# Fourier-layer tokenizer with channel normalization, MLP head, attention and experts

A Trainium2 kernel in raw Bass, and a series of changes to it. Each change is traced through the code, then its result is given.

The kernel sends 32 quads of four images through a stem, Fourier mixing layers and a head, and then runs attention and expert steps over the tokens. `quads` emits the same sequence of `body` calls on each engine; body n works on the front of quad visit n, counted over the stem, the layers and the head, while finishing visits n - 1 and n - 2. The tensor engine does the transforms, mixing and convolutions into PSUM, the scalar engine reads them and applies activations, and the vector engine forms sums of squares, normalizes and transposes. In the passing kernel gpsimd computes the reciprocal roots in `rsqrt_half`, reorders modes and builds the mixing weights, while sync moves data to and from DRAM. Ordering between engines, and between most dependent instructions on one engine, comes from counted semaphores such as `ss_done`, `norm_step`, `xout_done` and `w_added`.

## The inputs

The reference program's inputs, by name, type and shape:

~~~text
x: float32 [128, 64, 64, 3]
L0_tok_fc0_w: float32 [3, 32]
L0_tok_fc0_b: float32 [32]
L0_tok_ln0_g: float32 [32]
L0_tok_ln0_b: float32 [32]
L0_tok_w1r: float32 [4, 32, 32, 12, 12]
L0_tok_w1i: float32 [4, 32, 32, 12, 12]
L0_tok_w2r: float32 [4, 32, 32, 12, 12]
L0_tok_w2i: float32 [4, 32, 32, 12, 12]
L0_tok_conv_w: float32 [4, 32, 32]
L0_tok_conv_b: float32 [4, 32]
L0_tok_ln_g: float32 [4, 32]
L0_tok_ln_b: float32 [4, 32]
L0_tok_fc1_w: float32 [32, 128]
L0_tok_fc1_b: float32 [128]
L0_tok_fc2_w: float32 [128, 64]
L0_tok_fc2_b: float32 [64]
L0_tok_fc3_w: float32 [64, 1]
L0_tok_fc3_b: float32 [1]
L0_attn_Wq: float32 [64, 64]
L0_attn_bq: float32 [64]
L0_attn_Wk: float32 [64, 64]
L0_attn_bk: float32 [64]
L0_attn_Wv: float32 [64, 64]
L0_attn_bv: float32 [64]
L0_attn_Wo: float32 [64, 64]
L0_attn_bo: float32 [64]
L0_ffn_gamma: float32 [64]
L0_ffn_beta: float32 [64]
L0_ffn_Wr: float32 [64, 8]
L0_ffn_br: float32 [8]
L0_ffn_W1: float32 [8, 64, 128]
L0_ffn_b1: float32 [8, 128]
L0_ffn_W2: float32 [8, 128, 64]
L0_ffn_b2: float32 [8, 64]
~~~

## The kernel

This version passes the check below. Parts that the changes do not touch are left out, as marked.

~~~python
import concourse.bass as bass
from concourse import mybir
from contextlib import ExitStack
B, HH, WW, CH, LAYERS, M = 128, 64, 64, 32, 4, 12
QUADS = B // 4
KX = M + 1
MODES = KX * M
COMP = 4
EPS = 1e-5
F1, F2 = 128, 64
OCH = 4
ROUNDS = 2 * (CH // OCH)
PARTS = ((0, 4), (4, 3), (7, 3), (10, 3))
LOW_K = 7
RUN = KX * CH
D, E, H = 64, 8, 128
PAIRS = 8
STEPS = B // 2 // PAIRS
STORED = ("stem", "layer")
MIXED = ("layer", "head")
def vit_tower(nc, x, p, cst, out, scratch):
    f32, i32, f32r = mybir.dt.float32, mybir.dt.int32, mybir.dt.float32r
    ALU, ACT, AX = mybir.AluOpType, mybir.ActivationFunctionType, mybir.AxisListType
    xmodes, ymodes, hstore, tok, fc0_rows = scratch
    ctx = ExitStack()
    with ctx:
        def sb(name, shape, dt=f32):
            return ctx.enter_context(nc.sbuf_tensor(name, shape, dt))
        def sem(name):
            return ctx.enter_context(nc.semaphore(name))
# ... lines 31 to 51 left out
        with nc.sbuf_tensor("mix_room", [128, 5120], f32) as mix_room:
# ... lines 53 to 77 left out
        c_inh = sb("c_inh", [128, 64])
        c_sign = sb("c_sign", [128, 8])
        conv_bd = sb("conv_bd", [128, LAYERS, 128])
        conv_now = sb("conv_now", [128, 128])
        bias_row = sb("bias_row", [1, LAYERS * 32])
        bias_now = sb("bias_now", [1, 32])
        one_row = sb("one_row", [1, 32])
        g_all = sb("g_all", [128, 2, 5])
        g_now = sb("g_now", [128, 2])
        half_power = sb("half_power", [128, 64])
        fc1_w = sb("fc1_w", [128, F1])
        fc1_b = sb("fc1_b", [128, 1])
        fc2_w = sb("fc2_w", [128, F2])
        fc2_b = sb("fc2_b", [128, 1])
        fc3_w = sb("fc3_w", [128, 32])
        fc3_b = sb("fc3_b", [128, 1])
        def bank(name, shape=[128, 512]):
            return ctx.enter_context(nc.psum_tensor(name, shape, f32))
        ps_y, ps_t1, ps_t2 = bank("ps_y", [128, 2, 512]), bank("ps_t1"), bank("ps_t2")
        ps_s, ps_f = bank("ps_s", [128, 2, 512]), bank("ps_f", [128, 2, 512])
        ps = [ps_y[:, 0, :], ps_y[:, 1, :], ps_t1[:, :], ps_t2[:, :]]
        s = {n: sem(n) for n in (
            "const_in", "const_zero", "fc0_center", "fc0_copied", "fc0_stored", "fc0_placed", "conv_center", "conv_placed",
            "pads_zero", "fc1_shift", "x_loaded", "x_ready", "x_turned", "x_copied", "conv_ready", "g_ready", "bias_ready",
            "h_loaded0", "h_loaded1", "h_stored0", "h_stored1", "y_loaded", "xmodes_stored", "ymodes_stored",
            "y_done", "sq_done", "y_read", "ss_done", "var_done", "norm_step", "xhat_done", "t1_done", "act_done", "t2_done",
            "px_done", "f_done", "tw_done", "fw_done", "fw_read", "xout_done", "iw_done", "iw_read",
            "x_low", "x_high", "first_low", "first_high", "mix_done", "mix_sum", "mix_read", "w_raw", "w_zero", "w_scaled", "w_added",
            "xt_done", "fc1_done", "g1_done", "fc2_done", "g2_done", "fc3_done", "tok_done", "tok_stored0", "tok_stored1")}
        h_loaded = [s["h_loaded0"], s["h_loaded1"]]
        h_stored = [s["h_stored0"], s["h_stored1"]]
        tok_stored = [s["tok_stored0"], s["tok_stored1"]]
        x_half = [s["x_low"], s["x_high"]]
        x_first = [s["first_low"], s["first_high"]]
        primed = []
        def wait(eng, name, value):
            if isinstance(value, int) and value <= 0:
                return
            which = s[name] if isinstance(name, str) else name
            eng.wait_ge(which, value + sum(start for other, start in primed if other is which))
        def then(eng, name, value):
            wait(eng, name, value)
            if not isinstance(value, int):
                eng.nop(nofuse=True)
        def modes_wanted(half, seq, chunk, ph):
            return KX * (seq - 1) + (LOW_K if half == 0 else KX), 16 * (QUADS * ph + 8 * chunk + 8)
        def modes_part(half, chunk, c):
            m0, m1 = (0, LOW_K * M) if half == 0 else (LOW_K * M, MODES)
            src = xmodes[8 * chunk:8 * chunk + 8].rearrange("q (i c) (a m) -> a c (q i) m", i=4, a=COMP)
            dst = xm[half][32 * c:32 * c + 32, :, :]
            if c < 2:
                return [(dst, src[c][:, :, m0:m1])]
            return [(dst.rearrange("p (s i) m -> p i s m", i=2)[:, image],
                     src[c].rearrange("p (s i) m -> p i s m", i=2)[:, 1 - image, :, m0:m1]) for image in range(2)]
        def weight_views(slot, cols):
            dst = wslot[:, M:MODES, slot, cols].rearrange("p (k m) o -> p o k m", m=M)
            return dst, w2_raw[:, :, :].rearrange("p o (k m) -> p o k m", m=M)[:, :, ::-1, :]
        block = ctx.enter_context(nc.Block())
        LAST = QUADS * LAYERS
        def quads(eng, body, unroll=False):
            def rest(ph, kind, nxt):
                for base, slots in ((8, (0, 3)), (16, (1, 2))):
                    if unroll:
                        for q in range(base, base + 8):
                            body(QUADS * ph + q, q, kind, kind, kind, kind, ph, mixed=KX * 4 * ph, slots=slots)
                    else:
                        with eng.Fori(base, base + 8) as q:
                            body(QUADS * ph + q, q, kind, kind, kind, kind, ph, mixed=KX * 4 * ph, slots=slots)
                for q in range(24, 32):
                    chunk, part = (q - 24) // 4, q % 4
                    body(QUADS * ph + q, q, kind, kind, kind, nxt if q == 31 else kind, ph, part=part, chunk=chunk,
                         seq=4 * ph + chunk)
            def begin(ph, old, kind):
                for q in range(2):
                    body(QUADS * ph + q, q, kind, old if q == 0 else kind, old, kind, ph, part=q, chunk=2, seq=4 * ph - 2)
            def second(ph, kind):
                for q in range(2, 8):
                    chunk, part = 2 + q // 4, q % 4
                    body(QUADS * ph + q, q, kind, kind, kind, kind, ph, part=part, chunk=chunk, seq=4 * ph - 4 + chunk)
            body(0, 0, "stem", None, None, "stem", 0)
            body(1, 1, "stem", "stem", None, "stem", 0)
            body(2, 2, "stem", "stem", "stem", "stem", 0)
            with eng.Fori(3, 8) as q:
                body(q, q, "stem", "stem", "stem", "stem", 0)
            rest(0, "stem", "layer")
            begin(1, "stem", "layer")
            with eng.Fori(1, LAYERS - 1) as ph:
                second(ph, "layer")
                rest(ph, "layer", "layer")
                begin(ph + 1, "layer", "layer")
            second(LAYERS - 1, "layer")
            rest(LAYERS - 1, "layer", "head")
            begin(LAYERS, "layer", "head")
            second(LAYERS, "head")
            with eng.Fori(8, QUADS - 1) as q:
                body(LAST + q, q, "head", "head", "head", "head", LAYERS, mixed=KX * 4 * LAYERS)
            body(LAST + QUADS - 1, QUADS - 1, "head", "head", "head", None, LAYERS, mixed=KX * 4 * LAYERS)
            body(LAST + QUADS, QUADS, None, "head", "head", None, LAYERS, mixed=KX * 4 * LAYERS)
# ... lines 176 to 188 left out
        TOK = PAIRS * 128
# ... lines 190 to 221 left out
        DVE_STEPS = 70
        a_consts = []
        def attention_load(sp):
            lst = [(q_wt, p["attn_Wq"].rearrange("o i -> i o")), (k_wt, p["attn_Wk"].rearrange("o i -> i o")),
                   (v_wt, p["attn_Wv"].rearrange("o i -> i o")), (o_wt, p["attn_Wo"].rearrange("o i -> i o")),
                   (q_b, p["attn_bq"].unsqueeze(1)), (k_b, p["attn_bk"].unsqueeze(1)),
                   (v_b, p["attn_bv"].unsqueeze(0).to_broadcast([D, D])), (o_b, p["attn_bo"].unsqueeze(0).to_broadcast([128, D])),
                   (gamma, p["ffn_gamma"].unsqueeze(0).to_broadcast([128, D])),
                   (beta, p["ffn_beta"].unsqueeze(0).to_broadcast([128, D])),
                   (r_b, p["ffn_br"].unsqueeze(0).to_broadcast([128, E])), (lower, cst["lower"]),
                   (r_w, p["ffn_Wr"]), (e_w1, p["ffn_W1"].rearrange("e d h -> d e h")),
                   (e_w2, p["ffn_W2"].rearrange("e h d -> h e d")), (e_b1, p["ffn_b1"].rearrange("e h -> h e")),
                   (e_b2, p["ffn_b2"]), (pick, cst["pick"].rearrange("p (e h) -> p e h", e=E))]
            for dst, src in lst:
                sp.dma_start(dst, src, allow_slow_non_contiguous=True).then_inc(a["const"], 16)
            a_consts.append(16 * len(lst))
        def run_steps(eng, attention, experts):
# ... lines 239 to 261 left out
        def attention_pool(pool):
            wait(pool, "mix_done", KX * 4 * LAYERS)
            nc.gpsimd.memset(ones, 1.0).then_inc(a["ones"], 1)
        def y_of(odd, both):
            return ps_f if both and odd else ps_y
# ... lines 267 to 438 left out
        def attention_vector(dve, newton):
            v_ = nc.vector
            def groups(t, w=D):
                return t.rearrange("p (n d) -> p n d", d=w)
            def spread(t, w=D):
                return t.unsqueeze(2).to_broadcast([128, PAIRS, w])
# ... lines 445 to 461 left out
            def attention(it, both):
# ... lines 463 to 467 left out
                def norm(dst, src, t):
# ... lines 469 to 479 left out
                    c[0] += 12
                    dve.wait_ge(a["step"], it * DVE_STEPS + c[0])
                    return v_.tensor_tensor(groups(dst), groups(cen), spread(a_rs), ALU.mult)
                if both:
# ... lines 484 to 489 left out
                dve.wait_ge(a["v"], it + 1)
                v_.tensor_tensor(groups(v_tok), groups(s_flat[0:D, :]), row(v_b, D, 2 * PAIRS), ALU.add).then_inc(a["vc"], 1)
                if both:
                    experts(it - 1, 4, 5)
# ... lines 494 to 500 left out
                link(v_.reciprocal(a_rs, a_var))
                v_.tensor_tensor(groups(pnorm), groups(prob), spread(a_rs), ALU.mult).then_inc(a["pn"], 1)
                if both:
                    experts(it - 1, 5, 9)
# ... lines 505 to 513 left out
                link(v_.tensor_tensor(groups(feat), groups(nrm2), row(gamma), ALU.mult))
                v_.tensor_tensor(groups(feat), groups(feat), row(beta), ALU.add).then_inc(a["feat"], 1)
                if both:
                    add_sum(it - 1)
# ... lines 518 to 532 left out
                link(v_.reciprocal(a_rs, a_var))
                v_.tensor_tensor(groups(wfull, E), groups(wfull, E), spread(a_rs, E), ALU.mult).then_inc(a["w"], 1)
                wait(dve, a["stored"], 32 * it)
                link(v_.tensor_copy(o_tok, h_res))
                assert c[0] == DVE_STEPS, c[0]
            dve.wait_ge(a["const"], a_consts[0])
            dve.wait_ge(s["y_done"], 8 * QUADS * (LAYERS + 1))
            dve.wait_ge(s["fc1_done"], 2 * 8 * QUADS)
            v_.memset(w_hl.bitcast(f32), 0.0)
# ... lines 542 to 552 left out
        def _(sp):
# ... lines 554 to 574 left out
            for dst, src in plain:
                sp.dma_start(dst, src, allow_slow_non_contiguous=True).then_inc(s["const_in"], 16)
            sp.wait_ge(s["const_zero"], 1)
            for dst, src in placed:
                sp.dma_start(dst, src, allow_slow_non_contiguous=True).then_inc(s["const_in"], 16)
            consts.append(16 * len(plain + placed))
            def load_x(n):
                then(sp, "x_ready", n)
                for ip in range(2):
                    sp.dma_start(x_in[:, ip, :], x[bass.ds(4 * n + 2 * ip, 2)].rearrange("i h w c -> (i h) (w c)")
                                 ).then_inc(s["x_loaded"], 16)
# ... lines 586 to 600 left out
            def load_y(n, q, chunks):
# ... lines 602 to 605 left out
                for sx in range(2):
                    for i in range(2):
                        sp.dma_start(y_kt[64 * sx + 32 * i:64 * sx + 32 * i + 2 * M, :, :], src[sx][i]).then_inc(s["y_loaded"], 16)
            def store_h(n, q, j):
                then(sp, "act_done", 8 * n + 4 * j + 4)
                sp.dma_start(hstore[bass.ds(q, 1), :, j, :].rearrange("a p n -> (a p) n"), h_new[j]
                             ).then_inc(h_stored[j], 16)
            def store_modes(n, q):
                then(sp, "xout_done", n + 1)
                sp.dma_start(xmodes[bass.ds(q, 1)].rearrange("a p n -> (a p) n"),
                             x_out[:, :, :, :].rearrange("p a k m -> p (a k m)")).then_inc(s["xmodes_stored"], 16)
            def load_part(half, seq, chunk, ph):
                mixed, stored = modes_wanted(half, seq, chunk, ph)
                then(sp, "mix_done", mixed)
                then(sp, "xmodes_stored", stored)
                for c in range(COMP):
                    for dst, src in modes_part(half, chunk, c):
                        sp.dma_start(dst, src).then_inc(x_half[half], 16)
            def store_part(part, seq, chunk):
                k0, kn = PARTS[part]
                then(sp, "mix_read", KX * seq + k0 + kn)
                dst = ymodes[8 * chunk:8 * chunk + 8].rearrange("q p n -> (q p n)").rearrange(
                    "(i g t k o) -> t i g k o", i=32, g=3 * COMP, t=4, k=KX)
                for t in range(4):
                    sp.dma_start(dst[t][:, :, k0:k0 + kn, :].rearrange("i g k o -> i g (k o)"),
                                 y_st[32 * t:32 * t + 32, :, 0:kn, :].rearrange("p g k o -> p g (k o)")
                                 ).then_inc(s["ymodes_stored"], 16)
            def store_tok(n, q, j):
                then(sp, "tok_done", 4 * (n - LAST) + 2 * j + 2)
                for wh in range(2):
                    for pr in range(2):
                        r = 32 * (2 * wh + pr)
                        sp.dma_start(tok[bass.ds(4 * q + 2 * j, 2), 2 * pr:2 * pr + 2, 512 * wh:512 * wh + 512].rearrange("i r n -> r i n"),
                                     t_w[r:r + 2, j, :].rearrange("p (i n) -> p i n", i=2)).then_inc(tok_stored[j], 16)
            def body(n, q, front, back1, back2, nxt, ph, part=None, chunk=None, seq=None, mixed=0, slots=None):
                known = isinstance(q, int)
                q1, q2 = ((q - 1) % QUADS, (q - 2) % QUADS) if known else (q - 1, q - 2)
                source = ph if chunk in (0, 1) else ph - 1
                if front == "stem" and nxt == "stem":
                    load_x(n + 1)
                if front in MIXED:
                    load_h(n, q, 1, 8 * n)
                if back2 == "head":
                    store_tok(n - 2, q2, 1)
                if back1 in STORED:
                    store_h(n - 1, q1, 0)
                if nxt in MIXED:
                    if known and q == QUADS - 1:
                        load_y(n + 1, 0, 4 * ph + 1)
                        load_h(n + 1, 0, 0, 8 * n + 4)
                    else:
                        load_y(n + 1, q + 1, 4 * ph - 4 + (q + 1) // 8 + 1 if known else 4 * ph)
                        load_h(n + 1, q + 1, 0, 8 * n + 4)
                if back1 == "head":
                    store_tok(n - 1, q1, 0)
                if back1 in STORED:
                    store_h(n - 1, q1, 1)
                if back2 in STORED:
                    store_modes(n - 2, q2)
                if part is not None:
                    store_part(part, seq, chunk)
                    if part == 0 and chunk != 0:
                        load_part(1, seq, chunk, source)
                    if part == 2 and chunk != 3:
                        load_part(0, seq + 1, chunk + 1, source)
                if part == 3 and chunk == 3 and front == "head":
                    attention_load(sp)
            quads(sp, body)
            store_tok(LAST + QUADS - 1, QUADS - 1, 1)
            for j in range(2):
                wait(sp, tok_stored[j], 64 * QUADS)
            attention_sync(sp)
        @block.gpsimd
        def _(pool):
            for which, start in primed:
                pool.sem_inc(which, start)
            for t in (fc3_w[:, :], fc0_bd, conv_bd[:, :, :], y_kt[:, :, :]):
                nc.gpsimd.memset(t, 0.0)
            nc.gpsimd.memset(half_power[:, :], -0.5)
            nc.gpsimd.memset(one_row[:, :], 1.0)
            nc.gpsimd.memset(x_cur, 1.0).then_inc(s["const_zero"], 1)
            pool.wait_ge(s["const_in"], consts[0])
            def load_raw(l, rnd, slots):
                parts = "riir" if slots[0] == 0 else "irri"
                o0, done = rnd * OCH % CH, l * ROUNDS + rnd
                then(pool, "w_added", 2 * done)
                for c, part in enumerate(parts):
                    rows = slice(32 * c, 32 * c + 32)
                    for dst, src in ((w1_raw, p[f"tok_w1{part}"]), (w2_raw, p[f"tok_w2{part}"])):
                        pool.dma_start(dst[rows, :, :].rearrange("p o m -> p (o m)"),
                                       src[bass.ds(l, 1), :, o0:o0 + OCH].rearrange("l i o k m -> (l i) (o k m)")
                                       ).then_inc(s["w_raw"], 16)
                if rnd == 0:
                    then(pool, "mix_done", KX * 4 * l)
                    nc.gpsimd.memset(wslot[:, M * M:MODES, :, :], 0.0).then_inc(s["w_zero"], 1)
            def add_weights(l, rnd, slot, second):
                o0, done = rnd * OCH % CH, l * ROUNDS + rnd
                then(pool, "w_scaled", 3 * done + 2 + second)
                view, rev = weight_views(slot, slice(o0, o0 + OCH))
                nc.gpsimd.tensor_tensor(view, view, rev, ALU.add).then_inc(s["w_added"], 1)
            def load_first(ph, half, c):
                mixed, stored = modes_wanted(half, 4 * ph, 0, ph)
                then(pool, "mix_done", mixed)
                then(pool, "xmodes_stored", stored)
                for dst, src in modes_part(half, 0, c):
                    pool.dma_start(dst, src).then_inc(x_first[half], 16)
            def rsqrt_half(n, j):
                then(pool, "ss_done", 8 * n + 4 * j + 4)
                nc.gpsimd.tensor_scalar(var[:, :], ss[:, j, :], 1.0 / CH, EPS, ALU.mult, ALU.add).then_inc(s["var_done"], 1)
                then(pool, "var_done", 2 * n + j + 1)
                nc.gpsimd.tensor_tensor(rstd[:, j, :], var[:, :], half_power[:, :], ALU.pow).then_inc(s["norm_step"], 1)
            def order_x(m):
                wait(pool, "xmodes_stored", 16 * m)
                then(pool, "fw_read", m + 1)
                for sx in range(2):
                    src = fw_sb[:, RUN * sx:RUN * sx + RUN].rearrange("p (k r) -> p k r", r=32)[:, :, 0:2 * M]
                    last = nc.gpsimd.tensor_copy(x_out[:, 2 * sx:2 * sx + 2, :, :], src.rearrange("p k (a m) -> p a k m", a=2))
                last.then_inc(s["xout_done"], 1)
            def body(n, q, front, back1, back2, nxt, ph, part=None, chunk=None, seq=None, mixed=0, slots=None):
                if slots is not None:
                    load_raw(ph, q - 8, slots)
                    if q >= 16:
                        load_first(ph, (q - 16) // 4, q % 4)
                if front == "stem":
                    rsqrt_half(n, 0)
                if back2 in STORED:
                    order_x(n - 2)
                if front in MIXED:
                    rsqrt_half(n, 0)
                if slots is not None:
                    for second in range(2):
                        add_weights(ph, q - 8, slots[second], second)
                if front is not None:
                    rsqrt_half(n, 1)
            quads(pool, body, unroll=True)
            attention_pool(pool)
        @block.tensor
        def _(pe):
            mm = nc.tensor.matmul
            pe.wait_ge(s["const_in"], consts[0])
            pe.wait_ge(s["const_zero"], 1)
            mm(ps_t1[0:4, 0:32], fc0_t, c_center, start=True, stop=True).then_inc(s["fc0_center"], 1)
            mm(ps_y[:, 0, 0:1], fc1_w[0:32, :], g_all[0:32, 1, 4:5], start=True, stop=True).then_inc(s["fc1_shift"], 1)
            for g in range(4):
# ... lines 750 to 766 left out
            def lift(n, k):
                pair = 4 * n + k
                pe.wait_ge(s["x_copied"], n + 1)
                wait(pe, "y_read", 2 * pair)
                for wh in range(2):
                    r = slice(64 * wh, 64 * wh + 49)
                    mm(ps_y[:, wh, :], x_tr[r, 128 * k:128 * k + 128], fc0_bd[r, :], start=True, stop=True).then_inc(s["y_done"], 1)
            def inv_w(n, j, fw_count, tw_count, to):
                i = n - QUADS
# ... lines 776 to 784 left out
            def inv_h(n, k, both):
                j, i, odds = k // 2, n - QUADS, (0, 1) if both else (k % 2,)
                if k % 2 == 0:
                    wait(pe, "iw_read", 2 * i + j + 1)
                    wait(pe, h_loaded[j], 16 * i + 16)
                wait(pe, "y_read", 2 * (4 * n + k))
                for odd in odds:
                    for image in range(2):
# ... lines 793 to 797 left out
            def conv(k, wh, both):
                for b in range(4):
                    at = 512 * (2 * (k % 2) + wh) + 128 * b
                    last = mm(y_of(k % 2, both)[:, wh, 128 * b:128 * b + 128], h_in[k // 2][:, at:at + 128], conv_now[:, :],
                              start=False, stop=(b == 3))
                last.then_inc(s["y_done"], 1)
            def turn_out(unit, kind, k, wh, tok_before):
                wait(pe, "xhat_done", unit + 1)
                wait(pe, "act_done", unit if kind in STORED else 8 * LAST)
                if kind == "head":
                    wait(pe, "xt_done", unit - 8 * LAST)
                    wait(pe, "tok_done", tok_before)
                for b in range(4):
                    last = nc.tensor.transpose(ps_t1[:, 128 * b:128 * b + 128], y_sb[2 * k + wh][:, 128 * b:128 * b + 128], ident[:, :])
                last.then_inc(s["t1_done"], 1)
            def turn_back(unit, k, wh):
                wait(pe, "act_done", unit + 1)
                wait(pe, "px_done", unit)
                for b in range(4):
                    at = 512 * (2 * (k % 2) + wh) + 128 * b
                    last = nc.tensor.transpose(ps_t2[:, 128 * b:128 * b + 128], h_new[k // 2][:, at:at + 128], ident[:, :])
                last.then_inc(s["t2_done"], 1)
            def fwd_h(m, j, to, mixed, iw_count, fw_count, y_count):
                then(pe, "px_done", 8 * m + 4 * j + 4)
                then(pe, "tw_done", 2 * m + j)
# ... lines 823 to 833 left out
            def fwd_w(m, iw_count, g1_count):
# ... lines 835 to 845 left out
                last.then_inc(s["fw_done"], 1)
            def mix(part, chunk, seq, ph, k, count, tw_count, to, free):
                k0 = PARTS[part][0]
                if k == 0 and part == 0 and chunk == 0:
                    pe.wait_ge(s["w_added"], 2 * ROUNDS * (ph + 1))
                    pe.wait_ge(s["bias_ready"], ph + 1)
                if k == 0 and part in (0, 2):
                    if chunk == 0:
                        pe.wait_ge(x_first[part // 2], 96 * (ph + 1))
                    else:
                        pe.wait_ge(x_half[part // 2], 96 * (3 * (ph if chunk == 1 else ph - 1) + chunk))
                wait(pe, "tw_done", tw_count)
                wait(pe, "y_read" if to is ps_y else "g1_done", free)
                wait(pe, "mix_read", KX * seq + k0 + k)
                for b in range(count):
                    kx = k0 + k + b
                    half = 0 if kx < LOW_K else 1
                    for g in range(3):
                        for t in range(4):
                            mode = kx * M + 4 * g + t
                            y = to[32 * t:32 * t + 32, b, 0:3 * COMP * CH].rearrange("p (a g o) -> p g a o", a=COMP, g=3)
                            last = mm(y[:, g], xm[half][:, :, mode - half * LOW_K * M],
                                      wslot[:, mode, :, :], start=True, stop=(mode > 0))
                            if mode == 0:
                                mm(to[0:32, b, 0:32], one_row[:, :], bias_now[:, :], start=False, stop=True)
                    last.then_inc(s["mix_done"], 1)
            def fc1(v, wh, iw_count, mixed):
                pe.wait_ge(s["xt_done"], v + 1)
                wait(pe, "g1_done", 2 * v - 1)
                wait(pe, "tw_done", 2 * LAST)
                wait(pe, "iw_read", iw_count)
                wait(pe, "mix_read", mixed)
                for i in range(2):
                    r = slice(32 * i, 32 * i + 32)
# ... lines 880 to 969 left out
            def head_slot(n, k, pair, turned, front, back2, kind, nxt, mixed, visit):
                i, v, opening = n - QUADS, 2 * pair, isinstance(pair, int) and pair == 0
                if front is None:
                    iw_count = 2 * LAST
                else:
                    iw_count = 2 * i + (1 if k == 0 else 3 if k == 3 and nxt in MIXED else 2)
                iw_later = iw_count + (1 if (k == 0 and front in MIXED) or (k == 2 and nxt in MIXED) else 0)
                fw_head[0] = LAST if back2 not in STORED else (LAST - 1 if k < 1 else LAST)
                if k == 1 and back2 in STORED:
                    fwd_w(n - 2, 2 * i + 2, 4 * pair)
                fc1(v, 0, iw_count, mixed)
                if not opening:
                    fc2(v - 1, 1)
                    turn_out(turned - 1, "head", k, 1, pair - 1)
                if visit is not None:
                    mix(*visit, ps_f, 2 * v + 1)
                if (k == 0 and front in MIXED) or (k == 2 and nxt in MIXED):
                    pe.wait_ge(s["g1_done"], 2 * v + 1)
                    if k == 0:
                        inv_w(n, 1, 0, 0, ps_f)
                    else:
                        inv_w(n + 1, 0, 0, 0, ps_f)
                if front is not None:
                    inv_h(n, k, False)
                if not opening:
                    fc3(pair - 1, 2 * pair + 2)
                if front is not None:
                    conv(k, 0, False)
                fc2(v, 0)
                fc1(v + 1, 1, iw_later, mixed if visit is None else mixed + visit[5])
                if kind is not None:
                    turn_out(turned, kind, (k + 1) % 4, 0, pair)
                fc2(v, 1)
                if front is not None:
                    conv(k, 1, False)
                fc2(v + 1, 0)
# ... lines 1006 to 1011 left out
        def _(act):
# ... lines 1013 to 1040 left out
            def g1(v, half):
                act.wait_ge(s["fc1_done"], 2 * v + half + 1)
                wait(act, "fc2_done", 2 * v + half - 1)
                src = (ps_s if half else ps_f)[:, :, :].rearrange("p a n -> p (a n)")
                af(h_new[0][:, 1024 * half:1024 * half + 1024], src, ACT.Gelu, bias=fc1_b[:, :]).then_inc(s["g1_done"], 1)
            def g2(v, pair, wh, pr):
                act.wait_ge(s["fc2_done"], 2 * v + pr + 1)
                wait(act, "fc3_done", pair)
                af(gelu2[2 * wh + pr], ps_t2[:, :], ACT.Gelu, bias=fc2_b[:, :]).then_inc(s["g2_done"], 1)
            def sign_w1(l, rnd, o, slots):
                done = l * ROUNDS + rnd
                wait(act, "w_raw", 128 * done + 128)
# ... lines 1053 to 1056 left out
                last.then_inc(s["w_scaled"], 1)
            def sign_w2(l, rnd, slot, second):
                if second:
                    wait(act, "w_added", 2 * (l * ROUNDS + rnd) + 1)
                af(w2_raw[:, :, :], w2_raw[:, :, :], ACT.Copy, scale=c_sign[:, 4 + slot:5 + slot]).then_inc(s["w_scaled"], 1)
            def body(n, q, front, back1, back2, nxt, ph, part=None, chunk=None, seq=None, mixed=0, slots=None):
                starts = isinstance(q, int) and q == 0
                if starts and front in MIXED:
                    act.wait_ge(s["y_done"], 8 * n)
                    af(conv_now[:, :], conv_bd[:, bass.ds(ph - 1, 1), :].rearrange("p l o -> p (l o)"), ACT.Copy
                       ).then_inc(s["conv_ready"], 1)
                if part == 0 and chunk == 0:
                    wait(act, "mix_done", KX * seq)
                    af(bias_now[:, :], bias_row[:, bass.ds(32 * ph, 32)], ACT.Copy, scale=float(HH * WW)).then_inc(s["bias_ready"], 1)
                for k in range(4):
# ... lines 1072 to 1075 left out
                    if k == 3 and starts and front in STORED:
                        wait(act, "act_done", 8 * n)
                        af(g_now[:, :], g_all[:, :, bass.ds(ph, 1)].rearrange("p a l -> p (a l)"), ACT.Copy).then_inc(s["g_ready"], 1)
                        act.wait_ge(s["g_ready"], ph + 1)
                    if back1 == "head":
                        pair = 4 * (n - 1 - LAST) + k
                        v, opening = 2 * pair, isinstance(pair, int) and pair == 0
                        if opening:
                            for j in range(2):
                                act.wait_ge(h_stored[j], 16 * LAST)
                            act.wait_ge(s["t2_done"], 8 * LAST)
                        g1(v, 0)
                        if not opening:
# ... lines 1089 to 1138 left out
        def _(dve):
# ... lines 1140 to 1155 left out
            def groups(t):
                return t.rearrange("p (a c) -> p a c", c=32)
            def copy_x(n):
                dve.wait_ge(s["x_turned"], n + 1)
                wait(dve, "y_done", 8 * n)
                v_.tensor_copy(x_tr[0:113, :], ps_s[0:113, 0, :]).then_inc(s["x_copied"], 1)
            def turn_z(n, j, of):
                i = n - QUADS
                wait(dve, "iw_done", 2 * i + j + 1)
                dve.wait_ge(s["y_done"], 8 * (n - 1) + 4 * j + 4)
                v_.transpose(z_kx[j].rearrange("p (o w) -> p o w", w=32), flat(of).rearrange("p (k o) -> p o k", o=32)
                             ).then_inc(s["iw_read"], 1)
            def turn_w(m, j, of):
                wait(dve, "f_done", 2 * m + j + 1)
                wait(dve, "fw_done", m)
                v_.transpose(t_w[:, j, :].rearrange("p (c k) -> p c k", k=32), flat(of).rearrange("p (w c) -> p c w", c=32)
                             ).then_inc(s["tw_done"], 1)
            def turn_modes(m):
                wait(dve, "fw_done", m + 1)
                wait(dve, "xout_done", m)
                v_.transpose(fw_sb[:, :], ps_s[:, :, 0:RUN]).then_inc(s["fw_read"], 1)
            def normed(unit, half, k, wh):
                dve.wait_ge(s["y_read"], unit + 1)
                dve.wait_ge(s["norm_step"], half + 1)
                at = 16 * (2 * (k % 2) + wh)
                v_.tensor_tensor(groups(y_sb[2 * k + wh]), groups(y_sb[2 * k + wh]),
                                 rstd[:, k // 2, at:at + 16].unsqueeze(2).to_broadcast([128, 16, 32]), ALU.mult
                                 ).then_inc(s["xhat_done"], 1)
            def sums(unit, k, wh):
                dve.wait_ge(s["sq_done"], unit + 1)
                at = 16 * (2 * (k % 2) + wh)
                v_.tensor_reduce(ss[:, k // 2, at:at + 16], groups(y_sq[wh]), AX.X, ALU.add).then_inc(s["ss_done"], 1)
            def mix(part, seq, k, count, of):
                k0 = PARTS[part][0]
                for b in range(count):
                    at = KX * seq + k0 + k + b
                    dve.wait_ge(s["mix_done"], at + 1)
                    if k + b == 0:
                        wait(dve, "ymodes_stored", 64 * (4 * seq + part))
                    total = mix_sum[:, 12 * b:12 * b + 12]
                    y = groups(of[:, b, 0:3 * COMP * CH])
                    v_.tensor_reduce(total, y, AX.X, ALU.add).then_inc(s["mix_sum"], 1)
                    dve.wait_ge(s["mix_sum"], at + 1)
                    v_.scalar_tensor_tensor(y_st[:, :, k + b, :], total.unsqueeze(2).to_broadcast([128, 3 * COMP, CH]), -1.0 / CH, y, ALU.mult, ALU.add).then_inc(s["mix_read"], 1)
            def take_xt(unit, wh):
                v = unit - 8 * LAST
                dve.wait_ge(s["t1_done"], unit + 1)
                wait(dve, "fc1_done", 2 * v - 2)
                v_.tensor_copy(xt[wh], ps_t1[:, :]).then_inc(s["xt_done"], 1)
            def take_tok(pair, k, m):
                dve.wait_ge(s["fc3_done"], pair + 1)
                if k % 2 == 0:
                    wait(dve, tok_stored[k // 2], 64 * (m - LAST))
                    wait(dve, "fw_done", LAST)
                dst = tok_sb[:, k // 2, :, k % 2, :, :]
                if k % 2:
                    dst = dst[:, ::-1, :, :]
                v_.tensor_scalar(dst.rearrange("p i b h -> p b i h"), ps_t1[:, :].rearrange("p (b i h) -> p b i h", b=4, i=2),
                                 fc3_b[:, :], None, ALU.add).then_inc(s["tok_done"], 1)
            def body(n, q, front, back1, back2, nxt, ph, part=None, chunk=None, seq=None, mixed=0, slots=None):
                for k in range(4):
                    unit = 2 * (4 * n + k)
                    turned, kind = unit - 6, front if k == 3 else back1
                    fresh, (m, kn) = front if k >= 2 else back1, (n, k - 2) if k >= 2 else (n - 1, k + 2)
                    inner = back1 == "head"
                    visit = (part, seq, k - 1, 2 if k == 1 else PARTS[part][1] - 2) if part is not None and k % 2 == 1 else None
                    both = front in MIXED and not inner
                    if visit is not None and front == "stem":
                        mix(*visit, ps_f)
                    if inner:
                        head_slot(n, k, unit, turned, front, back2, kind, nxt, fresh, m, kn, visit)
                        continue
                    if not both:
                        if k == 0 and back2 in STORED:
                            turn_w(n - 2, 1, ps_f)
                        if k == 2 and back2 in STORED:
                            turn_modes(n - 2)
                        if k == 2 and back1 in STORED:
                            turn_w(n - 1, 0, ps_f)
                        if k == 3 and nxt in MIXED:
                            turn_z(n + 1, 0, ps_s)
                    for wh in range(2):
                        if kind == "head":
                            take_xt(turned + wh, wh)
                        if fresh is not None:
                            normed(2 * (4 * m + kn) + wh, 2 * m + kn // 2, kn, wh)
                        if wh == 0 and k == 3 and front == "stem" and nxt == "stem":
                            copy_x(n + 1)
                    if both:
                        if k == 0:
                            turn_w(n - 2, 1, ps_s)
                        if k == 1:
                            turn_z(n, 1, ps_s)
                        if k == 2:
                            turn_w(n - 1, 0, ps_s)
                        if k == 3 and nxt in MIXED:
                            turn_z(n + 1, 0, ps_s)
                        if visit is not None:
                            mix(*visit, ps_y)
                    if front is not None:
                        sums(unit, k, 0)
                        if k == 1 and both:
                            turn_modes(n - 2)
                        sums(unit + 1, k, 1)
            def head_slot(n, k, unit, turned, front, back2, kind, nxt, fresh, m, kn, visit):
                pair = 4 * (n - 1 - LAST) + k
                opening = isinstance(pair, int) and pair == 0
                if k == 0 and back2 in STORED:
                    turn_w(n - 2, 1, ps_f)
                if k == 1 and back2 in STORED:
                    turn_modes(n - 2)
                if not opening:
                    take_xt(turned - 1, 1)
                    if fresh is not None or k == 2:
                        late = 2 * (4 * n + k - 3)
                        normed(late + 1, 2 * n - 2 + (k + 1) // 2, (k + 1) % 4, 1)
                if visit is not None:
                    mix(*visit, ps_f)
                if k == 0 and front in MIXED:
                    turn_z(n, 1, ps_f)
                if k == 2 and nxt in MIXED:
                    turn_z(n + 1, 0, ps_f)
                if not opening:
                    take_tok(pair - 1, (k - 1) % 4, n - 1 if k else n - 2)
                if front is not None:
                    sums(unit, k, 0)
                if kind is not None:
                    take_xt(turned, 0)
                if fresh is not None:
                    normed(2 * (4 * m + kn), 2 * m + kn // 2, kn, 0)
                if front is not None:
                    sums(unit + 1, k, 1)
            def newton(eng, step, at, r, t, v):
                eng.wait_ge(step, at)
                v_.tensor_scalar(t.bitcast(i32), v.bitcast(i32), 1, None, ALU.logical_shift_right).then_inc(step, 1)
                eng.wait_ge(step, at + 1)
                v_.tensor_scalar(r.bitcast(i32), t.bitcast(i32), -1, 0x5F3759DF, ALU.mult, ALU.add).then_inc(step, 1)
                for i in range(3):
                    eng.wait_ge(step, at + 2 + 3 * i)
                    v_.tensor_tensor(t, r, r, ALU.mult).then_inc(step, 1)
                    eng.wait_ge(step, at + 3 + 3 * i)
                    v_.scalar_tensor_tensor(t, t, -0.5, v, ALU.mult, ALU.mult).then_inc(step, 1)
                    eng.wait_ge(step, at + 4 + 3 * i)
                    v_.scalar_tensor_tensor(r, t, 1.5, r, ALU.add, ALU.mult).then_inc(step, 1)
            copy_x(0)
            quads(dve, body)
# ... lines 1302 to 1335 left out
_PARAMS = ["tok_fc0_w", "tok_fc0_b", "tok_ln0_g", "tok_ln0_b", "tok_w1r", "tok_w1i", "tok_w2r", "tok_w2i", "tok_conv_w",
# ... lines 1337 to 1339 left out
def kernel(**inputs):
# ... lines 1341 to 1347 left out
    x = nc.dram_tensor("x_dram", arrays["x_dram"].shape, f32, kind="ExternalInput").ap()
    p, cst = {}, {}
    for name in _PARAMS:
        arr = _np.ascontiguousarray(inputs[f"L0_{name}"])
        arrays[f"in_{name}"] = arr
        p[name] = nc.dram_tensor(f"in_{name}", arr.shape, f32, kind="ExternalInput").ap()
    for name, arr in transform_tables().items():
        arrays[f"table_{name}"] = arr
        cst[name] = nc.dram_tensor(f"table_{name}", arr.shape, f32, kind="ExternalInput").ap()
    out = nc.dram_tensor("out_dram", (B, HH, WW), f32, kind="ExternalOutput").ap()
    scratch = [nc.dram_tensor(n, shape, f32, kind="Internal").ap() for n, shape in (
# ... lines 1359 to 1364 left out
~~~

## The check

Each version is built for the chip and then run in the instruction-level simulator with its race detector on. The run must end, and the outputs must be finite and agree with the reference within bounds. A version can fail by a data race (a PSUM bank conflict among them), a semaphore race, a deadlock, NaN or inf, wrong values, a read of memory that it has not written, or a refusal by the build. The simulator fills memory that was never written with NaN and refuses most reads of bytes that still belong to an earlier tile.

## Change 1, to the kernel above

~~~diff
--- before.py
+++ after.py
@@ -13,6 +13,7 @@
 PARTS = ((0, 4), (4, 3), (7, 3), (10, 3))
 LOW_K = 7
 RUN = KX * CH
+NEWTON = 9
 D, E, H = 64, 8, 128
 PAIRS = 8
 STEPS = B // 2 // PAIRS
@@ -726,17 +727,16 @@
                     load_raw(ph, q - 8, slots)
                     if q >= 16:
                         load_first(ph, (q - 16) // 4, q % 4)
-                if front == "stem":
+                if front is not None:
                     rsqrt_half(n, 0)
                 if back2 in STORED:
                     order_x(n - 2)
-                if front in MIXED:
-                    rsqrt_half(n, 0)
                 if slots is not None:
-                    for second in range(2):
-                        add_weights(ph, q - 8, slots[second], second)
+                    add_weights(ph, q - 8, slots[0], 0)
                 if front is not None:
                     rsqrt_half(n, 1)
+                if slots is not None:
+                    add_weights(ph, q - 8, slots[1], 1)
             quads(pool, body, unroll=True)
             attention_pool(pool)
         @block.tensor
~~~

The change adds the constant `NEWTON` and, in the gpsimd `body`, runs `rsqrt_half(n, 0)` ahead of `order_x(n - 2)` for every front and the second `add_weights` after `rsqrt_half(n, 1)`. Two things are to be checked: whether `ss_done` can reach `8 * n + 4` without `order_x(n - 2)` having run, and whether `ss_done` can reach `8 * n + 8` without the second `w_added` increment.

`sums` on the vector engine raises `ss_done` eight times per body, so `8 * n + 4` is reached by `sums(unit + 1, k, 1)` at `k == 1`. The order against `order_x` changes only for layer and head fronts. There `turn_modes(n - 2)` is issued before that reduction, and it waits for `xout_done` at n - 2, which `order_x(n - 3)` supplied in the previous gpsimd body. `order_x(n - 2)` raises `xout_done` to n - 1, the value that `store_modes(n - 2)` on sync and the next body's `turn_modes(n - 1)` wait for. On sync, body n - 1 issued `load_y` and the first `load_h` for n, and `load_h(n, q, 1, 8 * n)` already stands ahead of that store, so the first half does not depend on it.

The two adds of a round raise `w_added` to 2 * done + 1 and 2 * done + 2. `sign_w2` with `second` set needs the first value, and that add still precedes `rsqrt_half(n, 1)`. The second value is asked for by the next round's `load_raw`, in a later gpsimd body, and after 16 rounds by the tensor engine's `mix` at q = 24. The sums at k = 2 and 3 therefore complete. Each half still runs once, so `var_done` and `norm_step` keep their counts.

Verdict: it passes the check.

Result: the version passed the check.

## Change 2, to the kernel above

~~~diff
--- before.py
+++ after.py
@@ -13,6 +13,7 @@
 PARTS = ((0, 4), (4, 3), (7, 3), (10, 3))
 LOW_K = 7
 RUN = KX * CH
+NEWTON = 9
 D, E, H = 64, 8, 128
 PAIRS = 8
 STEPS = B // 2 // PAIRS
@@ -84,7 +85,6 @@
         one_row = sb("one_row", [1, 32])
         g_all = sb("g_all", [128, 2, 5])
         g_now = sb("g_now", [128, 2])
-        half_power = sb("half_power", [128, 64])
         fc1_w = sb("fc1_w", [128, F1])
         fc1_b = sb("fc1_b", [128, 1])
         fc2_w = sb("fc2_w", [128, F2])
@@ -681,7 +681,6 @@
                 pool.sem_inc(which, start)
             for t in (fc3_w[:, :], fc0_bd, conv_bd[:, :, :], y_kt[:, :, :]):
                 nc.gpsimd.memset(t, 0.0)
-            nc.gpsimd.memset(half_power[:, :], -0.5)
             nc.gpsimd.memset(one_row[:, :], 1.0)
             nc.gpsimd.memset(x_cur, 1.0).then_inc(s["const_zero"], 1)
             pool.wait_ge(s["const_in"], consts[0])
@@ -709,11 +708,6 @@
                 then(pool, "xmodes_stored", stored)
                 for dst, src in modes_part(half, 0, c):
                     pool.dma_start(dst, src).then_inc(x_first[half], 16)
-            def rsqrt_half(n, j):
-                then(pool, "ss_done", 8 * n + 4 * j + 4)
-                nc.gpsimd.tensor_scalar(var[:, :], ss[:, j, :], 1.0 / CH, EPS, ALU.mult, ALU.add).then_inc(s["var_done"], 1)
-                then(pool, "var_done", 2 * n + j + 1)
-                nc.gpsimd.tensor_tensor(rstd[:, j, :], var[:, :], half_power[:, :], ALU.pow).then_inc(s["norm_step"], 1)
             def order_x(m):
                 wait(pool, "xmodes_stored", 16 * m)
                 then(pool, "fw_read", m + 1)
@@ -726,17 +720,11 @@
                     load_raw(ph, q - 8, slots)
                     if q >= 16:
                         load_first(ph, (q - 16) // 4, q % 4)
-                if front == "stem":
-                    rsqrt_half(n, 0)
                 if back2 in STORED:
                     order_x(n - 2)
-                if front in MIXED:
-                    rsqrt_half(n, 0)
                 if slots is not None:
                     for second in range(2):
                         add_weights(ph, q - 8, slots[second], second)
-                if front is not None:
-                    rsqrt_half(n, 1)
             quads(pool, body, unroll=True)
             attention_pool(pool)
         @block.tensor
@@ -1176,7 +1164,7 @@
                 v_.transpose(fw_sb[:, :], ps_s[:, :, 0:RUN]).then_inc(s["fw_read"], 1)
             def normed(unit, half, k, wh):
                 dve.wait_ge(s["y_read"], unit + 1)
-                dve.wait_ge(s["norm_step"], half + 1)
+                dve.wait_ge(s["norm_step"], NEWTON * (half + 1))
                 at = 16 * (2 * (k % 2) + wh)
                 v_.tensor_tensor(groups(y_sb[2 * k + wh]), groups(y_sb[2 * k + wh]),
                                  rstd[:, k // 2, at:at + 16].unsqueeze(2).to_broadcast([128, 16, 32]), ALU.mult
@@ -1185,6 +1173,26 @@
                 dve.wait_ge(s["sq_done"], unit + 1)
                 at = 16 * (2 * (k % 2) + wh)
                 v_.tensor_reduce(ss[:, k // 2, at:at + 16], groups(y_sq[wh]), AX.X, ALU.add).then_inc(s["ss_done"], 1)
+            def rsqrt_half(n, j):
+                step, at, r, t, v = s["norm_step"], NEWTON * (2 * n + j), rstd[:, j, :], nt[:, :], var[:, :]
+                dve.wait_ge(s["ss_done"], 8 * n + 4 * j + 4)
+                v_.tensor_scalar(v, ss[:, j, :], 64.0 / 9.0 / CH, 64.0 / 9.0 * EPS, ALU.mult, ALU.add).then_inc(step, 1)
+                dve.wait_ge(step, at + 1)
+                v_.tensor_scalar(r.bitcast(i32), v.bitcast(i32), -0.5, float(0x5F3759DF), ALU.mult, ALU.add).then_inc(step, 1)
+                dve.wait_ge(step, at + 2)
+                v_.tensor_tensor(t, r, r, ALU.mult).then_inc(step, 1)
+                dve.wait_ge(step, at + 3)
+                v_.tensor_tensor(t, t, v, ALU.mult).then_inc(step, 1)
+                dve.wait_ge(step, at + 4)
+                v_.scalar_tensor_tensor(t, t, -10.0 / 3.0, t, ALU.add, ALU.mult).then_inc(step, 1)
+                dve.wait_ge(step, at + 5)
+                v_.scalar_tensor_tensor(r, t, 5.0, r, ALU.add, ALU.mult).then_inc(step, 1)
+                dve.wait_ge(step, at + 6)
+                v_.tensor_tensor(t, r, r, ALU.mult).then_inc(step, 1)
+                dve.wait_ge(step, at + 7)
+                v_.scalar_tensor_tensor(t, t, -4.5 / 64.0, v, ALU.mult, ALU.mult).then_inc(step, 1)
+                dve.wait_ge(step, at + 8)
+                v_.scalar_tensor_tensor(r, t, 1.5, r, ALU.add, ALU.mult).then_inc(step, 1)
             def mix(part, seq, k, count, of):
                 k0 = PARTS[part][0]
                 for b in range(count):
@@ -1257,6 +1265,8 @@
                         if k == 1 and both:
                             turn_modes(n - 2)
                         sums(unit + 1, k, 1)
+                    if k % 2 and front is not None:
+                        rsqrt_half(n, k // 2)
             def head_slot(n, k, unit, turned, front, back2, kind, nxt, fresh, m, kn, visit):
                 pair = 4 * (n - 1 - LAST) + k
                 opening = isinstance(pair, int) and pair == 0
@@ -1277,6 +1287,10 @@
                     turn_z(n + 1, 0, ps_f)
                 if not opening:
                     take_tok(pair - 1, (k - 1) % 4, n - 1 if k else n - 2)
+                    if k == 0:
+                        rsqrt_half(n - 1, 1)
+                    if k == 2 and front is not None:
+                        rsqrt_half(n, 0)
                 if front is not None:
                     sums(unit, k, 0)
                 if kind is not None:
~~~

The change moves `rsqrt_half` from gpsimd to the vector engine, replacing the `tensor_scalar` and `pow` with nine steps counted on `norm_step`, and drops `half_power`. Two things are to be checked: whether the bit-pattern seed and the 64/9-scaled polynomial steps leave `rstd` at the reciprocal root within bounds, and whether every half runs once, in order, before the `normed` that waits for `NEWTON * (half + 1)`, including in `head_slot`.

The first step stores v = 64/9 * (ss / CH + EPS), so the wanted root is (8/3) / sqrt(v). The seed is 0x5F3759DF minus half the bits of v. The Trainium skill's VectorE page says integer operands are converted to fp32; below 2^31 that spacing is at most 128, about 2e-5 relative, against the seed's own 3.4%. With u = v * r * r, steps three to six form r * (u * u - 10/3 * u + 5). This is 8/3 of the third-order step (3u² - 10u + 15) / 8, with error near 1e-4. Since -4.5/64 * v equals -0.5 * (ss / CH + EPS), the last three steps are a Newton step, leaving about 2e-8 before fp32 rounding.

Each half raises `norm_step` nine times. Plain bodies run half 2n after the sums of `k == 1` and half 2n + 1 after those of `k == 3`; `normed` uses them from k = 2 and from the next body's k = 0. In `head_slot`, `rsqrt_half(n - 1, 1)` at `k == 0` and `rsqrt_half(n, 0)` at `k == 2` stand above the first `normed` of their half. `opening` skips the former at n = LAST + 1, where plain body LAST already ran it.

Verdict: it passes the check.

Result: the version passed the check.

## Change 3, to the kernel above

~~~diff
--- before.py
+++ after.py
@@ -726,7 +726,7 @@
                     load_raw(ph, q - 8, slots)
                     if q >= 16:
                         load_first(ph, (q - 16) // 4, q % 4)
-                if front == "stem":
+                if front is not None:
                     rsqrt_half(n, 0)
                 if back2 in STORED:
                     order_x(n - 2)
~~~

The change widens the condition on the first `rsqrt_half(n, 0)` in the gpsimd `body` from `front == "stem"` to `front is not None`. Two things are to be checked: whether `ss_done` can reach `8 * n + 4` before `order_x(n - 2)` runs, and whether each half raises `var_done` and `norm_step` exactly once, as the counts in `rsqrt_half` and `normed` require.

For a layer front the vector engine issues `turn_modes(n - 2)` before `sums(unit + 1, k, 1)` at `k == 1`. That transpose waits for `xout_done` at n - 2, supplied by `order_x(n - 3)` one gpsimd body earlier. So `ss_done` can reach `8 * n + 4` while `order_x(n - 2)` is still queued, and the first place holds.

The `if front in MIXED:` call stays below `order_x`, so every layer or head body now runs `rsqrt_half(n, 0)` twice. The first is n = 32, from `begin(1, "stem", "layer")`. The first call's `pow` reads `var` and raises `norm_step`. The second call's `tensor_scalar` overwrites `var` after waiting for `ss_done` at 8 * 32 + 4, a count already met before that `pow` was issued. `order_x(30)` between them waits for `xmodes_stored` at 480, from the stores through sync's body 31, and for `fw_read` at 31, raised before that same count. The Trainium skill's GPSIMD page states that completion gates what waits on an instruction's semaphore and does not hold back the next Pool instruction, so the write of `var` is unordered against the read.

The extra increments are a second fault: the repeated `pow` lifts `norm_step` to 66 before `rsqrt_half(32, 1)` writes its half. It comes later, since the repeated `tensor_scalar` precedes that `pow`.

Verdict: it fails with a data race.

Result: the version failed with a data race.

~~~text
RaceCondition: Single-core race (core 0)
WRITE(big) without proper synchronization with prior op READ(big) which is Pool instruction #375, but this WRITE is only synchronized with Pool instructions through #374.
Prior Instruction I-3320 :  PL TensorTensor wait:S[var_done]>=65 out=[dt.float32@big_set+15488:[[19968, 128], [1, 64]]] in=[dt.float32@big_set+15616:[[19968, 128], [1, 64]], dt.float32@half_power_set:[[64, 128], [1, 64]]] op=AluOpType.pow  update:S[norm_step]++1
[cut]
~~~

## Change 4, on top of change 2

~~~diff
--- before.py
+++ after.py
@@ -100,7 +100,7 @@
             "const_in", "const_zero", "fc0_center", "fc0_copied", "fc0_stored", "fc0_placed", "conv_center", "conv_placed",
             "pads_zero", "fc1_shift", "x_loaded", "x_ready", "x_turned", "x_copied", "conv_ready", "g_ready", "bias_ready",
             "h_loaded0", "h_loaded1", "h_stored0", "h_stored1", "y_loaded", "xmodes_stored", "ymodes_stored",
-            "y_done", "sq_done", "y_read", "ss_done", "var_done", "norm_step", "xhat_done", "t1_done", "act_done", "t2_done",
+            "y_done", "sq_done", "y_read", "ss_done", "norm_step", "xhat_done", "t1_done", "act_done", "t2_done",
             "px_done", "f_done", "tw_done", "fw_done", "fw_read", "xout_done", "iw_done", "iw_read",
             "x_low", "x_high", "first_low", "first_high", "mix_done", "mix_sum", "mix_read", "w_raw", "w_zero", "w_scaled", "w_added",
             "xt_done", "fc1_done", "g1_done", "fc2_done", "g2_done", "fc3_done", "tok_done", "tok_stored0", "tok_stored1")}
@@ -1164,7 +1164,7 @@
                 v_.transpose(fw_sb[:, :], ps_s[:, :, 0:RUN]).then_inc(s["fw_read"], 1)
             def normed(unit, half, k, wh):
                 dve.wait_ge(s["y_read"], unit + 1)
-                dve.wait_ge(s["norm_step"], NEWTON * (half + 1))
+                dve.wait_ge(s["norm_step"], half + 1)
                 at = 16 * (2 * (k % 2) + wh)
                 v_.tensor_tensor(groups(y_sb[2 * k + wh]), groups(y_sb[2 * k + wh]),
                                  rstd[:, k // 2, at:at + 16].unsqueeze(2).to_broadcast([128, 16, 32]), ALU.mult
~~~

The change removes the semaphore `var_done` and makes `normed` wait for `norm_step` at `half + 1` instead of `NEWTON * (half + 1)`. Two things are to be checked: whether no remaining line names `var_done`, and whether the wait in `normed` is passed only once the last write of `rsqrt_half` to that half of `rstd` has completed.

In the version this starts from, the gpsimd `rsqrt_half` that used `var_done` is gone, and the vector engine's `rsqrt_half` counts only on `norm_step`. The tuple of semaphore names is where `var_done` still stood, so dropping it leaves no lookup behind.

One half raises `norm_step` nine times: half 0 ends at 9, half h at 9 * (h + 1). The ninth increment belongs to `v_.scalar_tensor_tensor(r, t, 1.5, r, ALU.add, ALU.mult)`, the last write of `rstd[:, j, :]`. That instruction is issued once the count is 8. In body 0 it is the last instruction of `k == 1`, and the next one is `normed` at `k == 2`, for half 0. Its new wait is for a count of 1, met since the first step of the half, and no step of `rsqrt_half` raises `y_read`, its other wait.

So `normed` reads `rstd[:, 0, 0:16]` with nothing ordering it after the final multiply. The Trainium skill's VectorE page warns that the drain between vector instructions does not make a same-engine read-after-write safe: stale values were measured without a semaphore. Every later half asks for a count passed still earlier.

Verdict: it fails with a data race.

Result: the version failed with a data race.

~~~text
RaceCondition: Single-core race (core 0)
READ(big) without proper synchronization with prior op WRITE(big) which is DVE instruction #22, but this READ is only synchronized with DVE instructions through #21.
Prior Instruction I-30899 : DVE TensorScalarPtr wait:S[norm_step]>=8 out=[dt.float32@big_set+15488:[[19968, 128], [1, 64]]] in=[dt.float32@big_set+15680:[[19968, 128], [1, 64]], 1.5, dt.float32@big_set+15488:[[19968, 128], [1, 64]]] op0=AluOpType.add reverse0=False op1=AluOpType.mult reverse1=False apply_transpose=False is_tensor_scalar_addr=False is_scalar_tensor_tensor=True is_tensor_tensor_scan=False negate_second_output=False  update:S[norm_step]++1
[cut]
~~~
